# A change to a kernel

A Trainium2 kernel in raw Bass. Each change is traced through the code before it is run; then its result is given, and at the end why.

## The inputs

From the reference program:

~~~python
kernel_name = 'mk_decoder_preln_d2_seqx_r4_246d3b'
~~~

The reference program's inputs, by name, type and shape:

~~~text
x: float32 [4, 1024, 256]
ctx_1024: float32 [4, 77, 256]
fside_BxS2_0: float32 [4, 77]
mask_BxS2_bk0: bool [4, 77]
mask_BxS2_ff1: float32 [4, 77]
L0_attn_Wq: float32 [256, 256]
L0_attn_bq: float32 [256]
L0_attn_Wk: float32 [256, 256]
L0_attn_bk: float32 [256]
L0_attn_Wv: float32 [256, 256]
L0_attn_bv: float32 [256]
L0_attn_Wo: float32 [256, 256]
L0_attn_bo: float32 [256]
L0_attn_rel_W: float32 [3, 512]
L0_attn_rel_b: float32 [3]
L0_attn_logical_bias: float32 [16, 3]
L0_attn_gate_W: float32 [16, 256]
L0_attn_gate_b: float32 [16]
L0_xattn_Wq_w: float32 [256, 256]
L0_xattn_Wq_b: float32 [256]
L0_xattn_Wkv_w: float32 [512, 256]
L0_xattn_Wkv_b: float32 [512]
L0_xattn_out_w: float32 [256, 256]
L0_xattn_out_b: float32 [256]
L0_ffn_w_gate: float32 [1024, 256]
L0_ffn_w_up: float32 [1024, 256]
L0_ffn_w_down: float32 [256, 1024]
L1_attn_Wq: float32 [256, 1024]
L1_attn_Wk: float32 [256, 1024]
L1_attn_Wv: float32 [256, 1024]
L1_attn_Wb: float32 [256, 8]
L1_attn_Wa: float32 [256, 8]
L1_attn_A_log: float32 [8]
L1_attn_dt_bias: float32 [8]
L1_attn_Wg: float32 [256, 1024]
L1_attn_o_norm_w: float32 [128]
L1_attn_Wo: float32 [1024, 256]
L1_attn_W_fc: float32 [256, 1024]
L1_attn_W_proj: float32 [1024, 256]
L1_xattn_wq: float32 [256, 256]
L1_xattn_wk: float32 [256, 256]
L1_xattn_wv: float32 [256, 256]
L1_xattn_ln_gamma: float32 [256]
L1_xattn_ln_beta: float32 [256]
L1_xattn_dense_w: float32 [256, 256]
L1_xattn_dense_b: float32 [256]
L1_ffn_Wq: float32 [256, 256]
L1_ffn_Wk_c: float32 [256, 64]
L1_ffn_Wv_c: float32 [256, 64]
L1_ffn_Wk: float32 [64, 256]
L1_ffn_Wv: float32 [64, 256]
L1_ffn_Wo: float32 [256, 256]
L1_ffn_W_shared_in: float32 [256, 1024]
L1_ffn_W_shared_out: float32 [512, 256]
L1_ffn_W1_shared: float32 [256, 1024]
L1_ffn_W2_experts: float32 [8, 512, 256]
L1_ffn_Wg_gate: float32 [256, 2]
L1_ffn_We_gate: float32 [256, 8]
L1_ffn_group_bias: float32 [2]
L1_ffn_expert_bias: float32 [8]
L1_ffn_norm1_w: float32 [256]
L1_ffn_norm2_w: float32 [256]
~~~

## The kernel

This version passes the check below. Parts that the changes do not touch are left out, as marked.

~~~python
import numpy as np
from contextlib import ExitStack
import concourse.bass as bass
from concourse import mybir
F32 = mybir.dt.float32
BF16 = mybir.dt.bfloat16
ALU = mybir.AluOpType
ACT = mybir.ActivationFunctionType
AX = mybir.AxisListType
P = 128
B, S, D = 4, 1024, 256
T = B * S
TILES = T // P
TPB = S // P
KD = D // P
NH = 16
HD = D // NH
# ... lines 18 to 41 left out
    def sb(self, name, shape, dt=F32):
        return self.ctx.enter_context(self.nc.sbuf_tensor(f"{self.stage}_{name}", shape, dt))
# ... lines 44 to 52 left out
def rows_in(w):
    return w.rearrange("(c p) n -> p c n", p=P)
def stage_pre0(nc, d):
# ... lines 56 to 62 left out
    with ExitStack() as ctx:
        r = Room(nc, ctx, "pre0")
        ident = r.sb("ident", [P, P])
        wq, wk = r.sb("wq", [P, KD, D]), r.sb("wk", [P, KD, D])
        wrow = r.sb("wrow", [P, KD, NR])
        wlj, wri, wld = r.sb("wlj", [P, KD, 3]), r.sb("wri", [P, KD, 3]), r.sb("wld", [P, KD, 3])
        bq, bk = r.sb("bq", [P, KD]), r.sb("bk", [P, KD])
# ... lines 70 to 83 left out
        tp = [r.ps(f"tp{n}", [P, KD, P]) for n in range(2)]
# ... lines 85 to 92 left out
        def need(eng, name, value):
            if value > 0:
                eng.wait_ge(m[name], value)
        @block.sync
        def _(sp):
            def load(i):
                need(sp, "xn_done", (i - 1) * G)
                sp.dma_start(x[:, i % 2], d["x"][i * W:(i + 1) * W, :].rearrange("(s p) c -> p s c", p=P)).then_inc(m[f"x_in{i % 2}"], 16)
# ... lines 101 to 124 left out
            for i in range(GROUPS + 1):
                for n in range(4):
                    if i < GROUPS:
                        dst = d["q3"] if n < 2 else d["k3"]
# ... lines 129 to 152 left out
                pool.tensor_tensor(var[:], mv[:, i % 2, :, 1], eps[:], ALU.add).then_inc(m["va_done"], 1)
# ... lines 154 to 210 left out
            dve.tensor_scalar(bqs[:], bq[:], HD ** -0.5, None, ALU.mult).then_inc(m["consts"], 1)
# ... lines 212 to 220 left out
            dve.sem_inc(m["consts"], 1)
# ... lines 222 to 330 left out
def stage_attn0(nc, d):
    NB = S // P
    GR = 4
    ROWS = SPLIT * HD
# ... lines 335 to 341 left out
    with ExitStack() as ctx:
        r = Room(nc, ctx, "attn0")
        ident = r.sb("ident", [P, P])
        kt = r.sb("kt", [ROWS, NH, S], BF16)
        qt = r.sb("qt", [ROWS, 2, NH, P], BF16)
        vs = r.sb("vs", [P, NB, D])
        v32 = r.sb("v32", [P, NB, NH, 32])
# ... lines 349 to 359 left out
        sc = [r.ps(f"s{n}", [P, 2, 512]) for n in range(2)]
        tp = [r.ps(f"tp{n}", [P, 4, P]) for n in range(2)]
# ... lines 362 to 378 left out
        def need(eng, name, value):
            if not isinstance(value, int) or value > 0:
                eng.wait_ge(m[name], value)
# ... lines 382 to 384 left out
        def _(sp):
# ... lines 386 to 392 left out
            def keys(b, g):
                for slot in range(SPLIT):
                    sp.dma_start(kt[slot * HD:(slot + 1) * HD, g * GR:(g + 1) * GR],
                                 d["k3"][K_PART[slot], g * GR * HD:(g + 1) * GR * HD, bass.ds(b * S, S)]
                                 .rearrange("(h e) t -> e h t", e=HD)).then_inc(m[f"k_in{g}"], 16)
            def values(b):
                sp.dma_start(vs[:], d["v0"][bass.ds(b * S, S), :].rearrange("(n p) c -> p n c", p=P)).then_inc(m["v_in"], 16)
# ... lines 400 to 504 left out
        def _(act):
            act.preload_act_table_set("natural_log_exp_and_others")
            def relation(v, k, z, b, n):
# ... lines 508 to 513 left out
                c, sign, bias = ((0, 1.0, 0), (1, 1.0, 1), (0, -1.0, 3), (2, 1.0, 2))[n]
# ... lines 515 to 619 left out
def stage_mid0(nc, d):
    SK = 77
# ... lines 622 to 627 stand in the diff
        wo, wq, wk, wv = [r.sb(n, [P, KD, D]) for n in ("wo", "wq", "wk", "wv")]
        wx = r.sb("wx", [P, GR, D])
        bo, bx = r.sb("bo", [P, D]), r.sb("bx", [P, D])
        bq, bk, bks = r.sb("bq", [P, KD]), r.sb("bk", [P, KD]), r.sb("bks", [P, KD])
        bv = r.sb("bv", [SK, D])
        hm = r.sb("hm", [P, HH])
        cx, cxt = r.sb("cx", [SK, B, D]), r.sb("cxt", [P, KD, B * SK])
        kt = r.sb("kt", [P, KD, B, SK])
        kbd = r.sb("kbd", [P, B, KD, HH, SK])
        v32 = r.sb("v32", [SK, B, NH, 32])
        mski, mskf = r.sb("mski", [P, B * SK], mybir.dt.int32), r.sb("mskf", [P, B * SK])
        fb = r.sb("fb", [P, B, SK])
# ... lines 640 to 646 left out
        mx, sm = r.sb("mx", [P, 2, NH]), r.sb("sm", [P, 2, NH])
# ... lines 648 to 657 stand in the diff
        e = {n: [r.sem(f"{n}{z}") for z in range(4)] for n in ("in", "out")}
        block = ctx.enter_context(nc.Block())
        def need(eng, name, value):
            if value > 0:
                eng.wait_ge(m[name], value)
# ... lines 663 to 666 left out
        def _(sp):
            def load(t):
                z = t % 4
                need(sp, "at_mm", t - 3)
                need(sp, "x1_done", t - 3)
                sp.dma_start(a[:, z], d["attn"][t * P:(t + 1) * P, :]).then_inc(e["in"][z], 16)
                sp.dma_start(x[:, z], d["x"][t * P:(t + 1) * P, :]).then_inc(e["in"][z], 16)
            sp.dma_start(cx[:], d["ctx"].rearrange("(b k) c -> k b c", k=SK)).then_inc(m["ctx_in"], 16)
# ... lines 675 to 688 stand in the diff
            sp.wait_ge(m["zeroed"], 1)
# ... lines 690 to 698 stand in the diff
                t = tile(-1)
# ... lines 700 to 719 stand in the diff
                    pool.wait_ge(m["mx_done"], t + 1)
                    pool.tensor_tensor(pr[:, t % 4], pr[:, t % 4],
                                       mx[:, t % 2].rearrange("p (h o) -> p h o", o=1).to_broadcast([P, NH, SK]), ALU.subtract
                                       ).then_inc(m["sub_done"], 1)
                t = tile(1)
                if t is not None:
                    pool.wait_ge(m["rs_done"], t + 1)
# ... lines 727 to 730 left out
                if t is not None:
                    pool.wait_ge(m["mv_done"], t + 1)
                    need(pool, "xn_done", t - 3)
                    pool.tensor_tensor(var[:], mv[:, t % 4, 1:2], eps[:], ALU.add).then_inc(m["va_done"], 1)
                    pool.wait_ge(m["va_done"], t + 1)
                    pool.tensor_tensor(rstd[:, t % 4:t % 4 + 1], var[:], half[:], ALU.pow).then_inc(m["rstd_done"], 1)
                t = tile(6)
                if t is not None and t > 0:
# ... lines 739 to 769 stand in the diff
                    dve.tensor_scalar(xn[:, t % 2], x1[:, t % 4], mv[:, t % 4, 0:1], rstd[:, t % 4:t % 4 + 1], ALU.subtract, ALU.mult
                                      ).then_inc(m["xn_done"], 1)
                t = tile(2)
                if t is not None:
                    dve.wait_ge(m["fb_done"], 2 * t + 2)
                    need(dve, "sub_done", t - 1)
                    dve.reduce_max(mx[:, t % 2], pr[:, t % 4], AX.X).then_inc(m["mx_done"], 1)
                t = tile(1)
                if t is not None:
                    dve.wait_ge(m["exp_done"], t + 1)
                    need(dve, "pr_done", t - 1)
                    dve.reduce_sum(sm[:, t % 2], pr[:, t % 4], AX.X).then_inc(m["sum_done"], 1)
# ... lines 782 to 791 left out
                if t is not None:
# ... lines 793 to 796 left out
                    dve.bn_stats(st[:, t % 2], x1[:, t % 4]).then_inc(m["st_done"], 1)
                    dve.wait_ge(m["st_done"], t + 1)
# ... lines 799 to 808 stand in the diff
                    bias = fb[:, t // TPB:t // TPB + 1]
                    dve.tensor_tensor(pr[:, t % 4, 0:12].rearrange("p (g h) k -> p g h k", g=2),
                                      sc[:, 0:2, 0:6 * SK].rearrange("p g (h k) -> p g h k", k=SK),
# ... lines 812 to 828 stand in the diff
                    act.wait_ge(m["sub_done"], t + 1)
                    act.activation(pr[:, t % 4], pr[:, t % 4], ACT.Exp).then_inc(m["exp_done"], 1)
                t = tile(5)
                if t is not None:
# ... lines 833 to 838 stand in the diff
                    act.activation(pt[:, t % 2, k * HH:(k + 1) * HH], tp[0:SK], ACT.Copy).then_inc(m["pt_c"], 1)
# ... lines 840 to 842 left out
                if t is not None:
                    act.wait_ge(m["xt_mm"], t + 1)
                    need(act, "q_mm", t - 1)
                    act.activation(xt[:, t % 2], pb[:, 0:D], ACT.Copy).then_inc(m["xt_c"], 1)
                if tile(0) is not None:
# ... lines 848 to 853 stand in the diff
                        ins = act.activation(qt[:, t % 2, c * P:(c + 1) * P], pb[:, D + c * P:D + (c + 1) * P], ACT.Identity, bias=bq[:, c:c + 1])
                    ins.then_inc(m["qt_c"], 1)
                t = tile(0)
                if t is not None:
# ... lines 858 to 863 stand in the diff
            for c in range(KD):
# ... lines 865 to 883 stand in the diff
                    pe.wait_ge(m["v_done"], B)
                need(pe, "pt_c", 2 * t + k)
                for h in range(HH):
                    ins = pe.transpose(tp[0:SK, h], pr[:, t % 4, k * HH + h], ident[:])
                ins.then_inc(m["pt_mm"], 1)
            for tile in steps():
# ... lines 890 to 895 left out
                    ins.then_inc(m["at_mm"], 1)
# ... lines 897 to 902 stand in the diff
                        ins = pe.matmul(pc[:, 0:D], ot[:, t % 2, g], wx[:, g], start=g == 0, stop=g == GR - 1)
                    ins.then_inc(m["out_mm"], 1)
# ... lines 905 to 913 stand in the diff
                    need(pe, "qt_c", t)
                    for c in range(KD):
                        ins = pe.transpose(pb[:, c * P:(c + 1) * P], xn[:, t % 2, c * P:(c + 1) * P], ident[:])
                    ins.then_inc(m["xt_mm"], 1)
# ... lines 918 to 923 stand in the diff
                        for k in range(KD):
                            ins = pe.matmul(pb[:, D + c * P:D + (c + 1) * P], wq[:, k, c * P:(c + 1) * P], xt[:, t % 2, k * P:(k + 1) * P],
                                            start=k == 0, stop=k == KD - 1)
                    ins.then_inc(m["q_mm"], 1)
# ... lines 928 to 933 stand in the diff
                    for bank, at_col, c, h, n in ((0, 0, 0, 0, 6), (1, 0, 0, 6, 2), (1, 2, 1, 0, 4), (2, 0, 1, 4, 4)):
                        ins = pe.matmul(sc[:, bank, at_col * SK:(at_col + n) * SK], qt[:, t % 2, c * P:(c + 1) * P],
# ... lines 936 to 947 left out
def stage_ffn0(nc, d):
    INNER = 1024
    KI = INNER // P
    ROUND = 12582912.0
# ... lines 952 to 962 stand in the diff
        xn, xu, xqt = r.sb("xn", [P, 2, D]), r.sb("xu", [P, 2, D]), r.sb("xqt", [P, 2, KD, P], BF16)
        am, ainv, asc = [r.sb(n, [P, 4, 2]) for n in ("am", "ainv", "asc")]
        sx, sh = r.sb("sx", [P, 4, 2]), r.sb("sh", [P, 4, 1])
        hg, hh, hu = [r.sb(n, [P, 2, INNER]) for n in ("hg", "hh", "hu")]
        hqt = r.sb("hqt", [P, 2, KI, P], BF16)
# ... lines 968 to 979 stand in the diff
                eng.wait_ge(m[name], value)
# ... lines 981 to 984 left out
        def _(sp):
            def load(t):
                need(sp, "x3_done", t - 9)
                sp.dma_start(x[:, t % 10], d["x2"][t * P:(t + 1) * P, :]).then_inc(e["in"][t % 10], 16)
# ... lines 989 to 996 stand in the diff
                t = tile(-3)
                if t is not None and t >= 6:
                    load(t)
# ... lines 1000 to 1005 left out
# ... lines 1006 to 1012 stand in the diff
            for s, tile in steps():
                t = tile(1)
                if t is not None:
                    pool.wait_ge(m["rs_done"], t + 1)
                    need(pool, "xu_done", t - 1)
                    pool.tensor_scalar(xn[:, t % 2], x[:, t % 10], mv[:, t % 2, 0:1], rs[:, t % 2:t % 2 + 1], ALU.subtract, ALU.mult
                                       ).then_inc(m["xn_done"], 1)
                t = tile(2)
                if t is not None:
                    pool.wait_ge(m["xs_done"], t + 1)
                    need(pool, "xt_mm", t - 1)
                    pool.tensor_scalar(xu[:, t % 2], xn[:, t % 2], asc[:, t % 4, 0:1], ROUND, ALU.mult, ALU.add).then_inc(m["xu_done"], 1)
                t = tile(0)
                if t is not None:
                    pool.wait_ge(m["mv_done"], t + 1)
                    pool.tensor_tensor(va[:], mv[:, t % 2, 1:2], eps[:], ALU.add).then_inc(m["va_done"], 1)
                    pool.wait_ge(m["va_done"], t + 1)
                    need(pool, "xn_done", t - 1)
                    pool.tensor_tensor(rs[:, t % 2:t % 2 + 1], va[:], half[:], ALU.pow).then_inc(m["rs_done"], 1)
# ... lines 1032 to 1060 stand in the diff
                dve.wait_ge(m[inverse], t + 1)
                dve.reciprocal(asc[:, t % 4, k:k + 1], ainv[:, t % 4, k:k + 1]).then_inc(m[scale], 1)
            for s, tile in steps():
                t = tile(4)
                if t is not None:
                    dve.wait_ge(m["h_done"], t + 1)
                    need(dve, "sh_done", t - 3)
                    dve.tensor_reduce(am[:, t % 4, 1:2], hh[:, t % 2], AX.X, ALU.max, apply_absolute_value=True).then_inc(m["hm_done"], 1)
                u = tile(0)
                if u is not None:
                    dve.wait_ge(e["in"][u % 10], 16 * (u // 10) + 16)
                    dve.bn_stats(st[:, u % 2], x[:, u % 10]).then_inc(m["st_done"], 1)
# ... lines 1073 to 1079 left out
                if t is not None:
                    dve.wait_ge(m["xn_done"], t + 1)
                    need(dve, "sx_done", t - 3)
                    dve.tensor_reduce(am[:, t % 4, 0:1], xn[:, t % 2], AX.X, ALU.max, apply_absolute_value=True).then_inc(m["xm_done"], 1)
# ... lines 1084 to 1092 left out
                if t is not None:
                    dve.wait_ge(m["out_mm"], t + 1)
                    dve.wait_ge(m["sh_done"], t + 1)
# ... lines 1096 to 1117 stand in the diff
                    act.wait_ge(m["sx_done"], t + 1)
                    act.wait_ge(m["g_mm"], t + 1)
                    need(act, "h_done", t - 1)
                    act.activation(two(hg[:, t % 2]), pg[:], ACT.Silu, scale=sx[:, t % 4, 0:1]).then_inc(m["g_c"], 1)
# ... lines 1122 to 1128 left out
                if t is not None:
                    act.wait_ge(m["xt_mm"], t + 1)
                    need(act, "u_mm", t - 1)
                    act.activation(xqt[:, t % 2], px[:], ACT.Identity, bias=rnd[:]).then_inc(m["xt_c"], 1)
                t = tile(4)
                if t is not None:
# ... lines 1135 to 1162 stand in the diff
                    ins.then_inc(m["u_mm"], 1)
# ... lines 1164 to 1170 stand in the diff
                    ins.then_inc(m["ht_mm"], 1)
# ... lines 1172 to 1178 stand in the diff
                    ins.then_inc(m["out_mm"], 1)
# ... lines 1180 to 1186 stand in the diff
                    ins.then_inc(m["xt_mm"], 1)
# ... lines 1188 to 1190 left out
def stage_gdn_in(nc, d):
    NC = 3 * GD // 512
    with ExitStack() as ctx:
        r = Room(nc, ctx, "gin")
        ident = r.sb("ident", [P, P])
# ... lines 1196 to 1207 left out
        tp = [r.ps(f"tp{z}", [P, KD, P]) for z in range(2)]
# ... lines 1209 to 1221 left out
        def _(sp):
# ... lines 1223 to 1226 left out
            def load(p):
                for z in range(2):
                    hold(sp, r.passed, e["free"][z], p + 1)
                    sp.dma_start(x[:, z], d["x3"][bass.ds((p * 2 + z) * P, P), :]).then_inc(e["in"][z], 16)
# ... lines 1231 to 1356 left out
def stage_gdn_core(nc, d):
    HG = 4
    NG = GH // HG
    C = P
# ... lines 1361 to 1363 left out
    with ExitStack() as ctx:
        r = Room(nc, ctx, "core")
        ident = r.sb("ident", [P, P])
# ... lines 1367 to 1382 left out
        t64, x6 = r.sb("t64", [P, GH, 64]), r.sb("x6", [P, GH, 64])
        uf = r.sb("uf", [P, 2, GH, C])
        rr, dl = r.sb("rr", [P, GH, DK]), r.sb("dl", [P, GH, DK])
        st, sd = r.sb("S", [P, GH, DK]), r.sb("Sd", [P, GH, DK])
        o = r.sb("o", [P, 2, GH, DK])
        pa, pk, po = [[r.ps(f"p{a}{g}", [P, HG, C]) for g in range(2)] for a in "ako"]
# ... lines 1389 to 1399 left out
        def need(eng, name, value):
            if not isinstance(value, int) or value > 0:
                eng.wait_ge(m[name], value)
# ... lines 1403 to 1535 left out
        def _(act):
# ... lines 1537 to 1549 left out
            for c, q, a, x in steps(act):
                def keys(k):
                    y = x + 2
                    need(act, "tr_done", a * 4 + k + 1)
                    if k == 0:
                        need(act, "ktq_done", a - 1)
                    act.activation(kqt[:, y % 2, 2 * k:2 * k + 2].rearrange("p h b t -> p (h b) t"), pa[k % 2][:], ACT.Copy
                                   ).then_inc(m["kq_c"], 1)
# ... lines 1558 to 1892 left out
def stage_gdn_out(nc, d):
    FF = 1024
    KF = FF // P
    PAIRS = TILES // 2
    with ExitStack() as ctx:
        r = Room(nc, ctx, "gout")
        ident = r.sb("ident", [P, P])
        wg, wfc = r.sb("wg", [P, KD, GD]), r.sb("wfc", [P, KD, FF])
        wo, wp = r.sb("wo", [P, GH, D]), r.sb("wp", [P, KF, D])
# ... lines 1902 to 1926 left out
        def need(eng, name, value):
            if value > 0:
                eng.wait_ge(m[name], value)
# ... lines 1930 to 1987 left out
                    pool.tensor_tensor(va[:], mv[:, n, :, 1], eps[:, 0], ALU.add).then_inc(m["va_done"], 1)
                    pool.wait_ge(m["va_done"], p + 1)
                    need(pool, "xin_done", 2 * (p - 1))
                    pool.tensor_tensor(rs[:, n], va[:], half[:, 0:2], ALU.pow).then_inc(m["rs_done"], 1)
# ... lines 1992 to 2060 left out
                        dve.tensor_tensor(xm[:, p % 2, z], xin[:, p % 2, z], rows[z][:, 0:D], ALU.add).then_inc(m["xm_done"], 1)
# ... lines 2062 to 2226 left out
def stage_lin(nc, d):
    SK = 77
# ... lines 2229 to 2233 left out
        ident = r.sb("ident", [P, P])
        wq, wk, wv, wd = [r.sb(n, [P, KD, D]) for n in ("wq", "wk", "wv", "wd")]
# ... lines 2236 to 2240 left out
        cxt, kvr = r.sb("cxt", [P, KD, B * SK]), r.sb("kvr", [SK, B, 2, D])
# ... lines 2242 to 2252 left out
        y, z_, src = r.sb("y", [P, 2, D]), r.sb("z", [P, 4, D]), r.sb("src", [P, 4, D])
        px, pn, pt = [r.ps(n, [P, 512]) for n in ("px", "pn", "pt")]
        pq = [r.ps(f"pq{n}", [P, 512]) for n in range(2)]
        pa = r.ps("pa", [P, 512])
        py = [r.ps(f"py{n}", [P, 512]) for n in range(2)]
# ... lines 2258 to 2263 left out
        def need(eng, name, value):
            if value > 0:
                eng.wait_ge(m[name], value)
# ... lines 2267 to 2273 left out
            def load(t):
                need(sp, "xn_done", t - 3)
                sp.dma_start(x[:, t % 4], d["x4"][t * P:(t + 1) * P, :]).then_inc(e["x_in"][t % 4], 16)
# ... lines 2277 to 2350 left out
                pool.tensor_tensor(va[:], mv[:, s % 3, :, 1], eps[:], ALU.add).then_inc(m["va_done"], 1)
                pool.wait_ge(m["va_done"], s + 1)
                need(pool, "nm_done", s - 2)
                need(pool, "xn_done", tiles_at(s - 2, 1))
# ... lines 2355 to 2357 left out
                pool.tensor_tensor(rs[:, s % 3], va[:], half[:, 0:4], ALU.pow).then_inc(m["rs_done"], 1)
# ... lines 2359 to 2593 left out
def stage_pre1(nc, d):
    G = 4
    W = G * P
    DC = D // 4
# ... lines 2598 to 2602 left out
        ident = r.sb("ident", [P, P])
        wq = [r.sb(f"wq{n}", [P, KD, D]) for n in range(2)]
        wc = r.sb("wc", [P, KD, 2 * DC])
        wk = [r.sb(f"wk{n}", [DC, D]) for n in range(2)]
        wv = r.sb("wv", [2 * DC, D])
# ... lines 2608 to 2615 left out
        tp = [r.ps(f"tp{n}", [P, KD, P]) for n in range(2)]
# ... lines 2617 to 2623 left out
        def need(eng, name, value):
            if value > 0:
                eng.wait_ge(m[name], value)
        @block.sync
        def _(sp):
            def load(i):
                need(sp, "tp_done", (i - 1) * G)
                sp.dma_start(x[:, i % 2], d["src1"][i * W:(i + 1) * W, :].rearrange("(s p) c -> p s c", p=P)).then_inc(m[f"x_in{i % 2}"], 16)
# ... lines 2632 to 2772 left out
            def values(i, s):
                need(pe, "row_done", i * G + s)
                pe.matmul(rowp[:], kvc[DC:, i % 3, s * P:(s + 1) * P], wv[DC:], start=True, stop=True).then_inc(m["row_mm"], 1)
# ... lines 2776 to 2795 left out
def stage_attn1(nc, d):
    NB = S // P
# ... lines 2798 to 2801 left out
    ROWS = SPLIT * HD
# ... lines 2803 to 2807 left out
    with ExitStack() as ctx:
        r = Room(nc, ctx, "attn1")
        ident = r.sb("ident", [P, P])
        kt = [r.sb(f"kt{n}", [ROWS + 3, GR, S], BF16) for n in range(2)]
        qt = [r.sb(f"qt{n}", [ROWS + 3, GR, W], BF16) for n in range(4)]
        vs = r.sb("vs", [P, NB, GC])
        v32 = [r.sb(f"v32_{n}", [P, NB, GR, 32]) for n in range(2)]
# ... lines 2815 to 2921 left out
        def _(pool):
# ... lines 2923 to 2926 left out
            def values(v, w):
                pause(pool, "vs_in", (v * 2 + w // 2) * 16 + 16)
                pool.tensor_copy(v32[w // 2 % 2][:, :, :, 0:HD], vs[:].rearrange("p n (h e) -> p n h e", e=HD)).then_inc(m["v_ready"], 1)
# ... lines 2930 to 3080 left out
def stage_moe(nc, d):
# ... lines 3082 to 3087 left out
    ROUND = 12582912.0
# ... lines 3089 to 3093 left out
    with ExitStack() as ctx:
        r = Room(nc, ctx, "moe")
        ident = r.sb("ident", [P, P])
        wo = r.sb("wo", [P, KD, D])
# ... lines 3098 to 3103 left out
        upper, ones = r.sb("upper", [P, P]), r.sb("ones", [P, P])
# ... lines 3105 to 3107 left out
        a, src = r.sb("a", [P, 2, 2, D]), r.sb("src", [P, 2, 2, D])
# ... lines 3109 to 3145 left out
        def need(eng, name, value):
            if value > 0:
                eng.wait_ge(m[name], value)
# ... lines 3149 to 3244 left out
                pool.tensor_tensor(rs[:, p % 2], va[:, p % 2], half[:], ALU.pow).then_inc(m["rs_done"], 1)
# ... lines 3246 to 3299 left out
                dve.tensor_tensor(flat(xs[:, p % 2]), flat(src[:, p % 2]), wop[:], ALU.add).then_inc(m["xs_done"], 1)
# ... lines 3301 to 3653 left out
SCRATCH = {
    "q3": ((3, D, T), BF16), "k3": ((3, D, T), BF16), "v0": ((T, D), F32), "aux": ((T, 4 + 3 * NH), F32),
    "ljd": ((3, T), F32), "attn": ((T, D), F32),
    "x1": ((T, D), F32), "x2": ((T, D), F32), "x3": ((T, D), F32), "x4": ((T, D), F32), "x5": ((T, D), F32),
    "qkv": ((T, 3 * GD), F32), "ab": ((T, 2 * GH), F32), "o": ((T, GD), F32),
    "alr": ((TILES * GH, P), F32), "gar": ((TILES * GH, P), F32),
    "src1": ((T, D), F32), "q1": ((3, B * D, S), BF16), "k1": ((3, B * D, S), BF16), "v1": ((4 * T, D // 4), F32),
# ... lines 3661 to 3667 stand in the diff
    out = {"ident": np.eye(P, dtype=np.float32)}
    out["head_mask"] = np.repeat(np.eye(NH // 2, dtype=np.float32), HD, axis=0)
# ... lines 3670 to 3723 left out
~~~

## The check

Each version is built for the chip and then run in the instruction-level simulator with its race detector on. The run must end, and the outputs must be finite and agree with the reference within bounds. A version can fail by a data race, a semaphore race, a deadlock, NaN or inf, wrong values, a read of memory that it has not written, or a refusal by the build. The simulator fills memory that was never written with NaN and refuses most reads of bytes that still belong to an earlier tile.

## Change 1, to the kernel above

~~~diff
--- before.py
+++ after.py
@@ -622,6 +622,8 @@
     GR = 4
     HH = NH // 2
     AHEAD = 5
+    WIDE = 2048
+    ROUND = 12582912.0
     with ExitStack() as ctx:
         r = Room(nc, ctx, "mid0")
         ident = r.sb("ident", [P, P])
@@ -648,10 +650,15 @@
         pt = r.sb("pt", [SK, 2, NH, P])
         ot = r.sb("ot", [P, 2, GR, P])
         x2 = r.sb("x2", [P, 4, D])
+        wf = [r.sb(f"wf{n}", [P, WIDE]) for n in range(3)]
+        wt = [r.sb(f"wt{n}", [P, WIDE], BF16) for n in range(3)]
+        wsum, wall = r.sb("wsum", [P, 3]), r.sb("wall", [P, P, 3])
+        wscale, winv, rnd = r.sb("wscale", [P, 3]), r.sb("winv", [P, 3]), r.sb("rnd", [P, 1])
         sc = r.ps("sc", [P, 3, 512])
         tp = r.ps("tp", [P, HH, P])
         pa, pb, pc = [r.ps(n, [P, 512]) for n in ("pa", "pb", "pc")]
-        names = ("w_in wx_in zeroed bks_done ctx_in ctx_t ctx_c kv_mm kt_c kbd_done v_done msk fb_in "
+        names = ("wf_in0 wf_in1 wf_in2 abs_done wsum_out wall_in wtot_done wm_done ws_done wi_done clip_done add_done wt_done wt_out rnd_done "
+                 "wo_in bk_in bx_in hm_in wv_in w_in wx_in zeroed bks_done ctx_in ctx_t ctx_c kv_mm kt_c kbd_done v_done msk fb_in "
                  "at_mm at_c wo_mm xb_done x1_done st_done mv_done x1b_done va_done rstd_done xn_done xt_mm xt_c q_mm qt_c sc_mm fb_done "
                  "mx_done sub_done exp_done sum_done rs_done pr_done pt_mm pt_c pv_mm ot_c out_mm x2_done")
         m = {n: r.sem(n) for n in names.split()}
@@ -675,14 +682,16 @@
             for dst, src in ((ident[:], d["ident"]), (wk[:], rows_in(d["L0_xattn_Wkv_wT"][:, 0:D]))):
                 sp.dma_start(dst, src).then_inc(m["ctx_in"], 16)
             load(0)
-            for dst, src in (
-                (wo[:], rows_in(d["L0_attn_WoT"])), (bk[:], d["L0_xattn_Wkv_b_cols"][:, 0:KD]), (hm[:], d["head_mask"]),
-                (bo[:], d["L0_attn_bo"].partition_broadcast(P)),
-                (wv[:], rows_in(d["L0_xattn_Wkv_wT"][:, D:2 * D])), (bv[:], d["L0_xattn_Wkv_b"][D:2 * D].partition_broadcast(SK)),
-                (wq[:], rows_in(d["L0_xattn_Wq_wT"])),
-                (bx[:], d["L0_xattn_out_b"].partition_broadcast(P)), (bq[:], d["L0_xattn_Wq_b_cols"]),
+            for dst, src, name in (
+                (wo[:], rows_in(d["L0_attn_WoT"]), "wo_in"), (bo[:], d["L0_attn_bo"].partition_broadcast(P), "wo_in"),
+                (bk[:], d["L0_xattn_Wkv_b_cols"][:, 0:KD], "bk_in"), (bx[:], d["L0_xattn_out_b"].partition_broadcast(P), "bx_in"),
+                (hm[:], d["head_mask"], "hm_in"),
+                (wv[:], rows_in(d["L0_xattn_Wkv_wT"][:, D:2 * D]), "wv_in"),
+                (bv[:], d["L0_xattn_Wkv_b"][D:2 * D].partition_broadcast(SK), "wv_in"),
+                (wq[:], rows_in(d["L0_xattn_Wq_wT"]), "w_in"), (bq[:], d["L0_xattn_Wq_b_cols"], "w_in"),
             ):
-                sp.dma_start(dst, src).then_inc(m["w_in"], 16)
+                sp.dma_start(dst, src).then_inc(m[name], 16)
+            load(1)
             sp.dma_start(mski[:], d["mask_words"].rearrange("b k -> (b k)").partition_broadcast(P)).then_inc(m["fb_in"], 16)
             sp.dma_start(fb[:].rearrange("p b k -> p (b k)"), d["fside_BxS2_0"].rearrange("b k -> (b k)").partition_broadcast(P)
                          ).then_inc(m["fb_in"], 16)
@@ -690,9 +699,19 @@
             wxd = d["L0_xattn_out_wT"].rearrange("(g a e) n -> a e g n", g=GR, e=HD)
             for h in range(GR):
                 sp.dma_start(wx[32 * h:32 * h + HD], wxd[h]).then_inc(m["wx_in"], 16)
-            for t in range(1, 4):
+            for t in range(2, 4):
                 load(t)
+            for n, w in enumerate(("L0_ffn_w_gateT", "L0_ffn_w_upT", "L0_ffn_w_downT")):
+                sp.dma_start(wf[n][:].rearrange("p (c n) -> p c n", c=KD if n < 2 else WIDE // D), rows_in(d[w])).then_inc(m[f"wf_in{n}"], 16)
             for tile in steps():
+                t = tile(0)
+                if t in (16, 17, 18):
+                    n = t - 16
+                    sp.wait_ge(m["wt_done"], n + 1)
+                    sp.dma_start(d["wt"][n], wt[n][:]).then_inc(m["wt_out"], 16)
+                    if n == 0:
+                        sp.wait_ge(m["wi_done"], 1)
+                        sp.dma_start(d["winv"], winv[:]).then_inc(m["wt_out"], 16)
                 t = tile(8)
                 if t is not None and t >= 4:
                     load(t)
@@ -700,20 +719,22 @@
                 if t is not None:
                     sp.wait_ge(m["x2_done"], t + 1)
                     sp.dma_start(d["x2"][t * P:(t + 1) * P, :], x2[:, t % 4]).then_inc(e["out"][t % 4], 16)
+            sp.wait_ge(m["wt_out"], 64)
             for z in range(4):
                 sp.wait_ge(e["out"][z], 16 * TILES // 4)
         @block.gpsimd
         def _(pool):
             pool.memset(eps[:], 1e-5)
+            pool.memset(rnd[:], -ROUND).then_inc(m["rnd_done"], 1)
             pool.memset(half[:], -0.5)
             pool.memset(wx[:], 0.0).then_inc(m["zeroed"], 1)
-            pool.memset(v32[:], 0.0).then_inc(m["zeroed"], 1)
-            pool.wait_ge(m["zeroed"], 2)
-            pool.wait_ge(m["w_in"], 16 * 9)
+            pool.wait_ge(m["zeroed"], 1)
+            pool.wait_ge(m["wo_in"], 32)
             def add_bias(t):
                 pool.wait_ge(e["in"][t % 4], 32 * (t // 4) + 32)
                 pool.tensor_tensor(x[:, t % 4], x[:, t % 4], bo[:], ALU.add).then_inc(m["xb_done"], 1)
             add_bias(0)
+            pool.memset(v32[:], 0.0).then_inc(m["zeroed"], 1)
             for tile in steps():
                 t = tile(2)
                 if t is not None:
@@ -739,31 +760,51 @@
                     add_bias(t)
         @block.vector
         def _(dve):
-            dve.wait_ge(m["w_in"], 16 * 9)
+            dve.wait_ge(m["bk_in"], 16)
             dve.tensor_scalar(bks[:], bk[:], HD ** -0.5, None, ALU.mult).then_inc(m["bks_done"], 1)
-            dve.wait_ge(m["fb_in"], 32)
-            dve.tensor_scalar(mskf[:], mski[:], 1.0, None, ALU.min).then_inc(m["msk"], 1)
-            dve.wait_ge(m["msk"], 1)
-            dve.tensor_scalar(mskf[:], mskf[:], 1.0, 1e30, ALU.subtract, ALU.mult).then_inc(m["msk"], 1)
-            dve.wait_ge(m["msk"], 2)
-            dve.tensor_tensor(fb[:].rearrange("p b k -> p (b k)"), fb[:].rearrange("p b k -> p (b k)"), mskf[:], ALU.add).then_inc(m["msk"], 1)
-            dve.wait_ge(m["kt_c"], KD)
+            def mask():
+                dve.wait_ge(m["fb_in"], 32)
+                dve.tensor_scalar(mskf[:], mski[:], 1.0, None, ALU.min).then_inc(m["msk"], 1)
+                dve.wait_ge(m["msk"], 1)
+                dve.tensor_scalar(mskf[:], mskf[:], 1.0, 1e30, ALU.subtract, ALU.mult).then_inc(m["msk"], 1)
+                dve.wait_ge(m["msk"], 2)
+                dve.tensor_tensor(fb[:].rearrange("p b k -> p (b k)"), fb[:].rearrange("p b k -> p (b k)"), mskf[:], ALU.add).then_inc(m["msk"], 1)
             def keys(b):
+                if b == 0:
+                    dve.wait_ge(m["kt_c"], KD)
+                    dve.wait_ge(m["hm_in"], 16)
                 for c in range(KD):
                     dve.tensor_tensor(kbd[:, b, c], kt[:, c, b:b + 1].to_broadcast([P, HH, SK]),
                                       hm[:].rearrange("p (h o) -> p h o", o=1).to_broadcast([P, HH, SK]), ALU.mult
                                       ).then_inc(m["kbd_done"], 1)
             def values():
                 dve.wait_ge(m["zeroed"], 2)
+                dve.wait_ge(m["wv_in"], 32)
                 dve.wait_ge(m["kv_mm"], 2)
                 for b in range(B):
                     dve.tensor_tensor(v32[:, b, :, 0:HD], tp[0:SK, 2 * b:2 * b + 2].rearrange("k a (h e) -> k (a h) e", e=HD),
                                       bv[:].rearrange("k (h e) -> k h e", e=HD), ALU.add).then_inc(m["v_done"], 1)
-            keys(0)
-            values()
-            dve.wait_ge(m["msk"], 3)
+            def round_weights(t):
+                if t == 8:
+                    dve.wait_ge(m["wall_in"], 16)
+                    dve.reduce_sum(wscale[:], wall[:].rearrange("p q n -> p n q"), AX.X).then_inc(m["wtot_done"], 1)
+                    dve.wait_ge(m["wtot_done"], 1)
+                    dve.tensor_scalar(wscale[:], wscale[:], 1.0 / (P * WIDE), 1e-5, ALU.mult, ALU.max).then_inc(m["wm_done"], 1)
+                    dve.wait_ge(m["wm_done"], 1)
+                    dve.reciprocal(wscale[:], wscale[:]).then_inc(m["ws_done"], 1)
+                    dve.wait_ge(m["ws_done"], 1)
+                    dve.reciprocal(winv[:], wscale[:]).then_inc(m["wi_done"], 1)
+                if t in (9, 10, 11):
+                    n = t - 9
+                    dve.tensor_scalar(wf[n][:], wf[n][:], wscale[:, n:n + 1], 1.0, ALU.mult, ALU.min).then_inc(m["clip_done"], 1)
+                if t in (12, 13, 14):
+                    n = t - 12
+                    dve.wait_ge(m["clip_done"], n + 1)
+                    dve.tensor_scalar(wf[n][:], wf[n][:], -1.0, ROUND, ALU.max, ALU.add).then_inc(m["add_done"], 1)
             for tile in steps():
                 t = tile(4)
+                if t == 0:
+                    keys(0)
                 if t is not None:
                     dve.wait_ge(m["rstd_done"], t + 1)
                     need(dve, "xt_mm", t - 1)
@@ -799,10 +840,15 @@
                     need(dve, "xn_done", t - 3)
                     dve.bn_aggr(mv[:, t % 4], st[:, t % 2]).then_inc(m["mv_done"], 1)
                     need(dve, "x2_done", t - 7)
+                    need(dve, "bx_in", 16 if t == 0 else 0)
                     dve.tensor_tensor(x1b[:, t % 8], x1[:, t % 4], bx[:], ALU.add).then_inc(m["x1b_done"], 1)
-                    if t % TPB == 0 and t // TPB + 1 < B:
+                    if t % TPB == 1 and t // TPB + 1 < B:
                         keys(t // TPB + 1)
+                    if t == 1:
+                        mask()
                 t = tile(3)
+                if t == 0:
+                    dve.wait_ge(m["msk"], 3)
                 if t is not None:
                     dve.wait_ge(m["sc_mm"], t + 1)
                     need(dve, "pt_mm", 2 * (t - 3))
@@ -812,17 +858,41 @@
                                       bias.rearrange("p (o q) k -> p o q k", o=1).to_broadcast([P, 2, 6, SK]), ALU.add).then_inc(m["fb_done"], 1)
                     dve.tensor_tensor(pr[:, t % 4, 12:16], sc[:, 2, 0:4 * SK].rearrange("p (h k) -> p h k", k=SK), bias.to_broadcast([P, 4, SK]), ALU.add
                                       ).then_inc(m["fb_done"], 1)
+                if t == 0:
+                    values()
+                t = tile(0)
+                if t is not None:
+                    round_weights(t)
         @block.scalar
         def _(act):
-            act.wait_ge(m["w_in"], 16 * 9)
-            act.wait_ge(m["bks_done"], 1)
-            act.wait_ge(m["ctx_t"], 1)
-            for c in range(KD):
-                act.activation(cxt[:, c], sc[:, c, 0:B * SK], ACT.Copy).then_inc(m["ctx_c"], 1)
-            act.wait_ge(m["kv_mm"], 1)
-            for c in range(KD):
-                act.activation(kt[:, c].rearrange("p b k -> p (b k)"), sc[:, c, 0:B * SK], ACT.Identity, bias=bks[:, c:c + 1],
-                               scale=HD ** -0.5).then_inc(m["kt_c"], 1)
+            def contexts():
+                act.wait_ge(m["ctx_t"], 1)
+                for c in range(KD):
+                    act.activation(cxt[:, c], sc[:, c, 0:B * SK], ACT.Copy).then_inc(m["ctx_c"], 1)
+            def keys():
+                act.wait_ge(m["bks_done"], 1)
+                act.wait_ge(m["kv_mm"], 1)
+                for c in range(KD):
+                    act.activation(kt[:, c].rearrange("p b k -> p (b k)"), sc[:, c, 0:B * SK], ACT.Identity, bias=bks[:, c:c + 1],
+                                   scale=HD ** -0.5).then_inc(m["kt_c"], 1)
+            def round_weights(t):
+                if t < 3:
+                    act.wait_ge(m[f"wf_in{t}"], 16)
+                    act.activation(wt[t][:], wf[t][:], ACT.Abs, accum_out=wsum[:, t:t + 1]).then_inc(m["abs_done"], 1)
+                if t == 4:
+                    act.wait_ge(m["abs_done"], 3)
+                    act.dma_start(d["wsum"], wsum[:]).then_inc(m["wsum_out"], 16)
+                if t == 5:
+                    act.wait_ge(m["wsum_out"], 16)
+                    act.dma_start(wall[:].rearrange("p q n -> p (q n)"), d["wsum"].rearrange("q n -> (q n)").partition_broadcast(P)
+                                  ).then_inc(m["wall_in"], 16)
+                if t in (13, 14, 15):
+                    n = t - 13
+                    if n == 0:
+                        act.wait_ge(m["rnd_done"], 1)
+                    act.wait_ge(m["add_done"], n + 1)
+                    act.activation(wt[n][:], wf[n][:], ACT.Identity, bias=rnd[:]).then_inc(m["wt_done"], 1)
+            contexts()
             for tile in steps():
                 t = tile(1)
                 if t is not None:
@@ -833,6 +903,8 @@
                     act.wait_ge(m["at_mm"], t + 1)
                     need(act, "wo_mm", t - 1)
                     act.activation(at[:, t % 2], pa[:, 0:D], ACT.Copy).then_inc(m["at_c"], 1)
+                if t == 0:
+                    keys()
                 def weights_copy(t, k):
                     act.wait_ge(m["pt_mm"], 2 * t + k + 1)
                     need(act, "pv_mm", t - 1)
@@ -848,6 +920,8 @@
                     weights_copy(tile(0), 1)
                 t = tile(4)
                 if t is not None:
+                    if t == 0:
+                        act.wait_ge(m["w_in"], 32)
                     act.wait_ge(m["q_mm"], t + 1)
                     need(act, "sc_mm", t - 1)
                     for c in range(KD):
@@ -858,6 +932,7 @@
                     act.wait_ge(m["pv_mm"], t + 1)
                     need(act, "out_mm", t - 1)
                     act.activation(ot[:, t % 2].rearrange("p g n -> p (g n)"), pc[:], ACT.Copy).then_inc(m["ot_c"], 1)
+                    round_weights(t)
         @block.tensor
         def _(pe):
             pe.wait_ge(m["ctx_in"], 48)
@@ -865,19 +940,19 @@
                 for b in range(B):
                     ins = pe.transpose(sc[:, c, b * SK:(b + 1) * SK], cx[:, b, c * P:(c + 1) * P], ident[0:SK, 0:SK])
             ins.then_inc(m["ctx_t"], 1)
-            pe.wait_ge(m["w_in"], 16 * 9)
-            pe.wait_ge(m["ctx_c"], KD)
-            for c in range(KD):
-                for k in range(KD):
-                    ins = pe.matmul(sc[:, c, 0:B * SK], wk[:, k, c * P:(c + 1) * P], cxt[:, k], start=k == 0, stop=k == KD - 1)
-            ins.then_inc(m["kv_mm"], 1)
-            for b in range(B):
-                for k in range(KD):
-                    ins = pe.matmul(tp[0:SK, 2 * b:2 * b + 2].rearrange("k a n -> k (a n)"), cxt[:, k, b * SK:(b + 1) * SK], wv[:, k],
-                                    start=k == 0, stop=k == KD - 1)
-            ins.then_inc(m["kv_mm"], 1)
-            pe.wait_ge(m["kt_c"], KD)
-            pe.wait_ge(m["wx_in"], 64)
+            def context_keys():
+                pe.wait_ge(m["ctx_c"], KD)
+                for c in range(KD):
+                    for k in range(KD):
+                        ins = pe.matmul(sc[:, c, 0:B * SK], wk[:, k, c * P:(c + 1) * P], cxt[:, k], start=k == 0, stop=k == KD - 1)
+                ins.then_inc(m["kv_mm"], 1)
+            def context_values():
+                pe.wait_ge(m["wv_in"], 32)
+                for b in range(B):
+                    for k in range(KD):
+                        ins = pe.matmul(tp[0:SK, 2 * b:2 * b + 2].rearrange("k a n -> k (a n)"), cxt[:, k, b * SK:(b + 1) * SK], wv[:, k],
+                                        start=k == 0, stop=k == KD - 1)
+                ins.then_inc(m["kv_mm"], 1)
             def turn(t, k):
                 if k == 0:
                     pe.wait_ge(m["pr_done"], t + 1)
@@ -897,6 +972,8 @@
                 if tile(0) is not None:
                     turn(tile(0), 0)
                 t = tile(-1)
+                if t == 0:
+                    pe.wait_ge(m["wx_in"], 64)
                 if t is not None:
                     pe.wait_ge(m["ot_c"], t + 1)
                     for g in range(GR):
@@ -905,9 +982,13 @@
                 t = tile(5)
                 if t is not None:
                     pe.wait_ge(m["at_c"], t + 1)
+                    if t == 0:
+                        pe.wait_ge(m["wo_in"], 32)
                     for k in range(KD):
                         ins = pe.matmul(pa[:, D:2 * D], at[:, t % 2, k * P:(k + 1) * P], wo[:, k], start=k == 0, stop=k == KD - 1)
                     ins.then_inc(m["wo_mm"], 1)
+                if t == 0:
+                    context_keys()
                 t = tile(4)
                 if t is not None:
                     pe.wait_ge(m["xn_done"], t + 1)
@@ -918,6 +999,9 @@
                 if tile(0) is not None:
                     turn(tile(0), 1)
                 t = tile(4)
+                if t == 0:
+                    context_values()
+                    pe.wait_ge(m["w_in"], 32)
                 if t is not None:
                     pe.wait_ge(m["xt_c"], t + 1)
                     for c in range(KD):
@@ -928,6 +1012,8 @@
                 t = tile(3)
                 if t is not None:
                     b = t // TPB
+                    if t == 0:
+                        pe.wait_ge(m["kt_c"], KD)
                     pe.wait_ge(m["qt_c"], t + 1)
                     pe.wait_ge(m["kbd_done"], KD * b + KD)
                     need(pe, "fb_done", 2 * t)
@@ -952,11 +1038,9 @@
     LAST = TILES + 6
     with ExitStack() as ctx:
         r = Room(nc, ctx, "ffn0")
-        ident, ones = r.sb("ident", [P, P]), r.sb("ones", [P, P])
-        wf = [r.sb(f"wf{n}", [P, 2 * INNER]) for n in range(3)]
+        ident = r.sb("ident", [P, P])
         wt = [r.sb(f"wt{n}", [P, 2 * INNER], BF16) for n in range(3)]
-        wabs = r.sb("wabs", [P, 2 * INNER])
-        wsum, wscale, winv = r.sb("wsum", [P, 3]), r.sb("wscale", [P, 3]), r.sb("winv", [P, 3])
+        winv = r.sb("winv", [P, 3])
         rnd, half, eps = r.sb("rnd", [P, 1]), r.sb("half", [P, 1]), r.sb("eps", [P, 1])
         x = r.sb("x", [P, 10, D])
         st, mv, va, rs = r.sb("st", [P, 2, 6]), r.sb("mv", [P, 2, 2]), r.sb("va", [P, 1]), r.sb("rs", [P, 2])
@@ -968,12 +1052,11 @@
         x3 = r.sb("x3", [P, 4, D])
         pg, pu, ph = [r.ps(n, [P, 2, 512]) for n in ("pg", "pu", "ph")]
         px, po = r.ps("px", [P, KD, P]), r.ps("po", [P, 512])
-        names = ("consts id_in w_in0 w_in1 w_in2 abs_done tot_mm ws_done wr_done wi_done clip_done add_done wt_done st_done mv_done va_done rs_done xn_done xm_done xi_done xs_done "
+        names = ("consts id_in w_in0 w_in1 w_in2 wi_in st_done mv_done va_done rs_done xn_done xm_done xi_done xs_done "
                  "xu_done sx_done xt_mm xt_c g_mm u_mm g_c h_done hm_done hi_done hs_done hu_done sh_done ht_mm ht_c out_mm x3_done")
         m = {n: r.sem(n) for n in names.split()}
         e = {n: [r.sem(f"{n}{k}") for k in range(10 if n == "in" else 4)] for n in ("in", "out")}
         block = ctx.enter_context(nc.Block())
-        totals = (po[:, 0:1], px[:, 0, 0:1], ph[:, 0, 0:1])
         two = lambda v: v.rearrange("p (c n) -> p c n", c=2)
         def need(eng, name, value):
             if value > 0:
@@ -989,8 +1072,9 @@
             load(0)
             load(1)
             sp.dma_start(ident[:], d["ident"]).then_inc(m["id_in"], 16)
-            for n, w in enumerate(("L0_ffn_w_gateT", "L0_ffn_w_upT", "L0_ffn_w_downT")):
-                sp.dma_start(wf[n][:].rearrange("p (c n) -> p c n", c=KD if n < 2 else KI), rows_in(d[w])).then_inc(m[f"w_in{n}"], 16)
+            sp.dma_start(winv[:], d["winv"]).then_inc(m["wi_in"], 16)
+            for n in range(3):
+                sp.dma_start(wt[n][:], d["wt"][n]).then_inc(m[f"w_in{n}"], 16)
             for t in range(2, 6):
                 load(t)
             for s, tile in steps():
@@ -1006,7 +1090,6 @@
         @block.gpsimd
         def _(pool):
             pool.memset(eps[:], 1e-5)
-            pool.memset(ones[:], 1.0)
             pool.memset(rnd[:], -ROUND)
             pool.memset(half[:], -0.5).then_inc(m["consts"], 1)
             pool.wait_ge(m["consts"], 1)
@@ -1032,29 +1115,17 @@
                 t = tile(2)
                 if t is not None:
                     if t == 0:
-                        pool.wait_ge(m["wi_done"], 2)
+                        pool.wait_ge(m["wi_in"], 16)
                     need(pool, "h_done", t - 3)
                     pool.tensor_scalar(sx[:, t % 4], winv[:, 0:2], ainv[:, t % 4, 0:1], None, ALU.mult).then_inc(m["sx_done"], 1)
                 t = tile(5)
                 if t is not None:
-                    if t == 0:
-                        pool.wait_ge(m["wi_done"], 3)
                     pool.wait_ge(m["hi_done"], t + 1)
                     need(pool, "x3_done", t - 3)
                     pool.tensor_tensor(sh[:, t % 4], winv[:, 2:3], ainv[:, t % 4, 1:2], ALU.mult).then_inc(m["sh_done"], 1)
         @block.vector
         def _(dve):
             dve.wait_ge(m["consts"], 1)
-            def quantise_weights(n):
-                dve.wait_ge(m["tot_mm"], n + 1)
-                dve.tensor_scalar(wscale[:, n:n + 1], totals[n], 1.0 / (D * INNER), 1e-5, ALU.mult, ALU.max).then_inc(m["ws_done"], 1)
-                dve.wait_ge(m["ws_done"], n + 1)
-                dve.reciprocal(wscale[:, n:n + 1], wscale[:, n:n + 1]).then_inc(m["wr_done"], 1)
-                dve.wait_ge(m["wr_done"], n + 1)
-                dve.reciprocal(winv[:, n:n + 1], wscale[:, n:n + 1]).then_inc(m["wi_done"], 1)
-                dve.tensor_scalar(wf[n][:], wf[n][:], wscale[:, n:n + 1], 1.0, ALU.mult, ALU.min).then_inc(m["clip_done"], 1)
-                dve.wait_ge(m["clip_done"], n + 1)
-                dve.tensor_scalar(wf[n][:], wf[n][:], -1.0, ROUND, ALU.max, ALU.add).then_inc(m["add_done"], 1)
             def scales(t, k, found, inverse, scale):
                 dve.wait_ge(m[found], t + 1)
                 dve.tensor_scalar(ainv[:, t % 4, k:k + 1], am[:, t % 4, k:k + 1], 1e-5, 1.0 / 127.0, ALU.max, ALU.mult).then_inc(m[inverse], 1)
@@ -1096,22 +1167,10 @@
                     if t >= 4:
                         dve.wait_ge(e["out"][t % 4], 16 * (t // 4))
                     dve.scalar_tensor_tensor(x3[:, t % 4], po[:, 0:D], sh[:, t % 4], x[:, t % 10], ALU.mult, ALU.add).then_inc(m["x3_done"], 1)
-                if s < 3:
-                    quantise_weights(s)
         @block.scalar
         def _(act):
-            def absolute(n):
-                act.wait_ge(m[f"w_in{n}"], 16)
-                act.activation(wabs[:], wf[n][:], ACT.Abs, accum_out=wsum[:, n:n + 1]).then_inc(m["abs_done"], 1)
-            def levels(n):
-                act.wait_ge(m["add_done"], n + 1)
-                act.activation(wt[n][:], wf[n][:], ACT.Identity, bias=rnd[:]).then_inc(m["wt_done"], 1)
+            act.preload_act_table_set("silu_and_others")
             act.wait_ge(m["consts"], 1)
-            for n in range(3):
-                absolute(n)
-                act.wait_ge(m["abs_done"], n + 1)
-            levels(0)
-            levels(1)
             for s, tile in steps():
                 t = tile(3)
                 if t is not None:
@@ -1135,28 +1194,23 @@
                     act.wait_ge(m["hs_done"], t + 1)
                     need(act, "ht_mm", t - 1)
                     act.activation(hu[:, t % 2], hh[:, t % 2], ACT.Copy, bias=ROUND, scale=asc[:, t % 4, 1:2]).then_inc(m["hu_done"], 1)
-                if s == 2:
-                    levels(2)
         @block.tensor
         def _(pe):
             wg, wu = [two(wt[n][:]) for n in range(2)]
             wd = wt[2][:].rearrange("p (c n) -> p c n", c=KI)
-            pe.wait_ge(m["consts"], 1)
-            for n in range(3):
-                pe.wait_ge(m["abs_done"], n + 1)
-                pe.matmul(totals[n], ones[:], wsum[:, n:n + 1], start=True, stop=True).then_inc(m["tot_mm"], 1)
             pe.wait_ge(m["id_in"], 16)
             for s, tile in steps():
                 t = tile(3)
                 if t is not None:
                     pe.wait_ge(m["xt_c"], t + 1)
-                    need(pe, "wt_done", 2 if t == 0 else 0)
+                    need(pe, "w_in0", 16 if t == 0 else 0)
                     need(pe, "g_c", t)
                     for n in range(2):
                         for k in range(KD):
                             ins = pe.matmul(pg[:, n], xqt[:, t % 2, k], wg[:, k, n * 512:(n + 1) * 512], start=k == 0, stop=k == KD - 1)
                     ins.then_inc(m["g_mm"], 1)
                     need(pe, "h_done", t)
+                    need(pe, "w_in1", 16 if t == 0 else 0)
                     for n in range(2):
                         for k in range(KD):
                             ins = pe.matmul(pu[:, n], xqt[:, t % 2, k], wu[:, k, n * 512:(n + 1) * 512], start=k == 0, stop=k == KD - 1)
@@ -1164,7 +1218,6 @@
                 t = tile(5)
                 if t is not None:
                     pe.wait_ge(m["hu_done"], t + 1)
-                    need(pe, "ws_done", 3 if t == 0 else 0)
                     need(pe, "ht_c", t)
                     for c in range(KI):
                         ins = pe.transpose(ph[:, c // 4, c % 4 * P:(c % 4 + 1) * P], hu[:, t % 2, c * P:(c + 1) * P], ident[:])
@@ -1172,7 +1225,7 @@
                 t = tile(6)
                 if t is not None:
                     pe.wait_ge(m["ht_c"], t + 1)
-                    need(pe, "wt_done", 3 if t == 0 else 0)
+                    need(pe, "w_in2", 16 if t == 0 else 0)
                     need(pe, "x3_done", t)
                     for k in range(KI):
                         ins = pe.matmul(po[:, 0:D], hqt[:, t % 2, k], wd[:, k], start=k == 0, stop=k == KI - 1)
@@ -1180,7 +1233,6 @@
                 t = tile(2)
                 if t is not None:
                     pe.wait_ge(m["xu_done"], t + 1)
-                    need(pe, "ws_done", 2 if t == 0 else 0)
                     need(pe, "xt_c", t)
                     for c in range(KD):
                         ins = pe.transpose(px[:, c], xu[:, t % 2, c * P:(c + 1) * P], ident[:])
@@ -3661,7 +3713,7 @@
     "mx1": ((3 * 2 * NH, 16, P), BF16), "at1": ((4 * T, D // 4), F32),
     "latt": ((B * NH, S, HD), F32),
     "hid_s": ((2 * SORTED, 512), F32), "y_s0": ((SLOTS * P, D), F32), "y_s1": ((SLOTS * P, D), F32),
-    "x6": ((T, D), F32),
+    "wt": ((3, P, 2048), BF16), "winv": ((P, 3), F32), "wsum": ((P, 3), F32), "x6": ((T, D), F32),
 }
 def layout(inputs):
     a = {k: np.asarray(v) for k, v in inputs.items()}
~~~

### Trace

1. Hunks in order.
- mid0 constants `WIDE = 2048`, `ROUND`.
- mid0 SBUF: `wf[0..2]` fp32 [128,2048], `wt[0..2]` bf16, `wsum`, `wall` [128,128,3], `wscale`, `winv`, `rnd`; new semaphores.
- SP: `w_in` split into `wo_in`, `bk_in`, `bx_in`, `hm_in`, `wv_in`, `w_in`; `load(1)` earlier; `wf` loads; stores of `wt[n]`, `winv` on `wt_out`; final wait 64.
- Pool: `rnd` memset; `v32` memset moved after `add_bias(0)`; waits `zeroed` 1, `wo_in` 32.
- DVE: `mask`, `keys`, `values` moved into the loop; `round_weights` added.
- ACT: `contexts`, `keys`, `round_weights` (Abs, two DMAs, Identity).
- PE: `context_keys`, `context_values` moved into the loop; per-weight waits.
- ffn0: quantisation removed; `wt`, `winv` loaded from DRAM; table preload; `w_in0..2`, `wi_in` waits.
- SCRATCH gains `wt`, `winv`, `wsum`.

2. Split semaphores. `wo_in` gets two DMAs, waited at 32 by Pool and PE. `wv_in` two, waited at 32. `w_in` two (`wq`, `bq`), waited at 32 by PE and ACT. `bk_in`, `bx_in`, `hm_in` one each, waited at 16. Every wait is at the full count. `wt_out` gets three `wt` stores plus `winv`, 64, matching the final wait. `load(0)` and `load(1)` use `e["in"][0]` and `e["in"][1]`.

3. Pool. `eps`, `rnd`, `half`, `wx` memsets precede `pool.wait_ge(m["zeroed"], 1)`; the increment rides on the `wx` memset, after `eps` and `half`. `v32` is zeroed later with the second increment, and DVE `values()` waits `zeroed` 2. SP waits `zeroed` 1, which only the `wx` memset can give first.

4. PSUM `sc`. PE transposes the context into banks 0 and 1, ACT `contexts()` copies them (`ctx_c`), `context_keys()` waits `ctx_c` KD and overwrites, ACT `keys()` waits `kv_mm` 1 and increments `kt_c`, and the first score matmul waits `kt_c` KD. The chain is whole. Deadlock test: `tile(5)` reaches 0 one step before `tile(4)`. In that step ACT copies `at`, then `keys()` waits on `kv_mm`; PE issues the `wo` matmul after `at_c` 1, then `context_keys()`, needing only `ctx_c` from the prologue. No cycle.

5. PSUM `tp`. `context_values()` runs at `tile(4) == 0`; DVE `values()` at `tile(3) == 0` waits `kv_mm` 2; `turn` waits `v_done` B before its transposes, four steps later for `tile(0) == 0`. `cxt` is covered by PE's earlier `ctx_c` wait. Ordered.

6. DVE `keys` and `mask`. `keys(0)` sits at `tile(4) == 0` behind `kt_c` and `hm_in`. `keys(b+1)` moves to t = 1, 9, 17, giving `kbd_done` 4, 6, 8 in order after `keys(0)`, if this block is the `tile(5)` block: its `t = tile(...)` line is left out. With tile 5, t = 1 falls in the step where `tile(4) == 0`, after `keys(0)`; `mask()` runs in that step, and `msk` 3 is awaited a step later at `tile(3) == 0`. `rstd` must exist before `tile(4)` at the head of the step, which fits tile 5. PE needs `kbd_done` 4 only at t = 8.

7. Sum of absolute weights. ACT at t = 0, 1, 2 waits `wf_in{t}`, writes `wt[t]` as scrap and `wsum[:, t]`. At t = 4 it waits `abs_done` 3 and stores `wsum` to DRAM; at t = 5 it waits `wsum_out` 16 and loads the broadcast, 384 contiguous elements per partition, into `wall`. DVE at t = 8 waits `wall_in` 16 and reduces over q through the view `p n q`. The divisor `P * WIDE` = 262144 equals the old `D * INNER`. Both DMAs are plain fp32 copies from ACT, legal on HWDGE.

8. `wscale` chain on DVE. `wtot_done`, `wm_done`, `ws_done` each get a wait of 1 before the next reader. The clip at t = 9 reads `wscale` after DVE's `ws_done` wait. It writes `wf[n]` in place; ACT's Abs read of `wf[n]` is ordered through `abs_done` 3, the `wsum` store, `wsum_out`, the `wall` load and `wall_in`. The same chain orders the `wf` DMA writes before DVE's read. The question is whether the detector follows order through DMA issue and completion; each link is a wait on a full count, which the Trainium skill, "DMA: Bandwidth & Descriptors", names as the ordering a kernel has.

9. Rounding. t = 12, 13, 14 wait `clip_done` 1, 2, 3. ACT at t = 13, 14, 15 waits `add_done` 1, 2, 3 and `rnd_done` 1, then overwrites `wt[n]`. The earlier Abs write to `wt[n]` is closed by ACT's own `abs_done` 3 wait. Values are ROUND + {-1, 0, 1} minus ROUND, exact in bf16. DVE's t = 12 precedes ACT's t = 13 by a step, so no cycle.

10. Abs writes of `wsum`. The old code waited `abs_done` after each Abs because all wrote `wabs`; now outputs and accumulator columns are disjoint. Whether `accum_out` starts from zero is a builder matter; the call form is unchanged and the Trainium skill does not say.

11. SP stores. At `tile(0)` = 16 SP waits `wt_done` 1 before `load(24)`. ACT's t = 13 needs only tiles up to about 18, loaded in earlier steps. `winv` waits `wi_done` 1. All four complete before the stage ends by `wt_out` 64.

12. Removed PE waits. `wx_in` 64 returns at `tile(-1) == 0`; `wq` at `tile(4) == 0`; `wk` and `ident` stay under `ctx_in` 48; `wo` at `tile(5) == 0`. ACT's `bks` read waits `bks_done`. `bx` is read after `bx_in`.

13. ffn0. `winv` is read on Pool at `tile(2)`, t = 0, after `wi_in` 16; the `tile(5)` read comes later on the same engine. Does `sx` still wait for `ainv`? The removed `wi_done` 2 was a DVE increment, but only at t = 0; t ≥ 1 never had it. In this block no wait on `xi_done` stands, but the `xu` block earlier in the step, also `tile(2)`, waits `xs_done` t + 1, which follows `xi_done` in `scales`. `wg`, `wu`, `wd` wait `w_in0`, `w_in1`, `w_in2`. The `ws_done` waits guarded `totals` in `px`, `ph`, `po`, which are gone. `rnd`, read by ACT, is under `consts`. The set name `silu_and_others` cannot be confirmed: the Trainium skill does not say; the pattern matches its listed sets.

14. Space and semaphores. mid0 grows by 24576 + 12288 + 1536 bytes and small change per partition, about 38 KiB; lines 640 to 646 are left out, so no total. The printed tiles come to about 50 KiB, and `pr` about 20 KiB, far from 208 KiB. Twenty new semaphores bring the stage to about 70, under the 256 on the core, of which some are reserved; ffn0 loses some.

15. Weighing. No certain fault appears in the printed lines. Residual risks are the table set name at build, and the unseen tile offset in step 6. The riskiest new access is DVE's in-place write of `wf[n]` against ACT's Abs read, closed by `dve.wait_ge(m["wall_in"], 16)` at the end of the chain from `abs_done`. The forecast is a pass.

Verdict before the run: it passes the check (chance of passing: 66 in 100).

### Result

The version passed the check. It also gave the right result on a Trainium2 chip.

## Why change 1 passed

A near version failed with a data race:

~~~text
RaceCondition: Single-core race (core 0)
READ(mid0_bx) without proper synchronization with prior op WRITE(mid0_bx) that updates mid0_w_in to 16, but this READ only waited on mid0_w_in >= 0 since its last clear or decrement (64 increments before that are not counted). The prior op is SDMA packets on HWDGE queue of SP (qSPDynamicHW) engines 0,1,2,3,4,5,6,7,8,9,10,11,12,13,14,15 (#462 on engine 0).
Prior Instruction I-16137 :  SP DMACopy out=[dt.float32@mid0_bx_set:[[256, 128], [1, 256]]] in=[dt.float32@in_L0_xattn_out_b_set:[[0, 128], [1, 256]]] queue=qSPDynamicHW mode=Copy oob_is_err=True cce_op=AluOpType.bypass single_packet=False ant_dge_precooked=True  update:S[mid0_w_in]+=16
[cut]
~~~

From that version to this one (the hunks that bear on the fault; 2 others are left out):

~~~diff
--- before.py
+++ after.py
@@ -659,5 +659,5 @@
         pa, pb, pc = [r.ps(n, [P, 512]) for n in ("pa", "pb", "pc")]
         names = ("wf_in0 wf_in1 wf_in2 abs_done wsum_out wall_in wtot_done wm_done ws_done wi_done clip_done add_done wt_done wt_out rnd_done "
-                 "wo_in bk_in wv_in w_in wx_in zeroed bks_done ctx_in ctx_t ctx_c kv_mm kt_c kbd_done v_done msk fb_in "
+                 "wo_in bk_in bx_in hm_in wv_in w_in wx_in zeroed bks_done ctx_in ctx_t ctx_c kv_mm kt_c kbd_done v_done msk fb_in "
                  "at_mm at_c wo_mm xb_done x1_done st_done mv_done x1b_done va_done rstd_done xn_done xt_mm xt_c q_mm qt_c sc_mm fb_done "
                  "mx_done sub_done exp_done sum_done rs_done pr_done pt_mm pt_c pv_mm ot_c out_mm x2_done")
@@ -685,6 +685,6 @@
             for dst, src, name in (
                 (wo[:], rows_in(d["L0_attn_WoT"]), "wo_in"), (bo[:], d["L0_attn_bo"].partition_broadcast(P), "wo_in"),
-                (bk[:], d["L0_xattn_Wkv_b_cols"][:, 0:KD], "bk_in"), (bx[:], d["L0_xattn_out_b"].partition_broadcast(P), "w_in"),
-                (hm[:], d["head_mask"], "w_in"),
+                (bk[:], d["L0_xattn_Wkv_b_cols"][:, 0:KD], "bk_in"), (bx[:], d["L0_xattn_out_b"].partition_broadcast(P), "bx_in"),
+                (hm[:], d["head_mask"], "hm_in"),
                 (wv[:], rows_in(d["L0_xattn_Wkv_wT"][:, D:2 * D]), "wv_in"),
                 (bv[:], d["L0_xattn_Wkv_b"][D:2 * D].partition_broadcast(SK), "wv_in"),
@@ -773,5 +773,5 @@
                 if b == 0:
                     dve.wait_ge(m["kt_c"], KD)
-                    dve.wait_ge(m["w_in"], 64)
+                    dve.wait_ge(m["hm_in"], 16)
                 for c in range(KD):
                     dve.tensor_tensor(kbd[:, b, c], kt[:, c, b:b + 1].to_broadcast([P, HH, SK]),
@@ -841,4 +841,5 @@
                     dve.bn_aggr(mv[:, t % 4], st[:, t % 2]).then_inc(m["mv_done"], 1)
                     need(dve, "x2_done", t - 7)
+                    need(dve, "bx_in", 16 if t == 0 else 0)
                     dve.tensor_tensor(x1b[:, t % 8], x1[:, t % 4], bx[:], ALU.add).then_inc(m["x1b_done"], 1)
                     if t % TPB == 1 and t // TPB + 1 < B:
~~~

The change removes the single `dve.wait_ge(m["w_in"], 16 * 9)` at the head of DVE's program, which covered all nine loads, so each first read needs a wait that covers its load. The exposed read is `bx[:]` in `dve.tensor_tensor(x1b[:, t % 8], x1[:, t % 4], bx[:], ALU.add)`. It is kept right by `need(dve, "bx_in", 16 if t == 0 else 0)`, directly before it. `bx_in` counts one DMA, so 16 is its full count, and later trips follow on the same engine.

In the near version `bx` was loaded on `w_in`. The DVE wait on that semaphore was `dve.wait_ge(m["w_in"], 64)` inside `keys(0)`, called when `tile(4)` is 0. The message reports a read of `mid0_bx` that waited only on `mid0_w_in >= 0`, against the load I-16137. The reader is cut from the message, but it is likely the `x1b` add for t = 0, the only printed read of `bx` in this stage. That add therefore issues before `keys(0)`, with no wait on the load.

The rule comes from the Trainium skill, "DMA: Bandwidth & Descriptors": a DMA's data is known to have landed only once its full semaphore increment has arrived. The passing version also gave the right result on a chip; no chip run of the near version is shown.

The trace in hindsight. Steps 2 and 12 decided it: `bx_in` is awaited at its full 16 before `bx` is read. Step 15 ranked the `wf[n]` chain riskiest, but the near version broke at `bx`.

Step 14 is false: "The printed tiles come to about 50 KiB". The printed mid0 tiles from before the change sum to 81384 bytes per partition, 79.5 KiB. With the 38440 new bytes, the version still builds.

Steps 6 (tile offset), 10 (`accum_out` start), 13 (`silu_and_others`) and 14 (`pr` shape) rested on left-out lines or guesses. The pass settles the set name, the space and the ordering chain of step 8. The race message supports step 6: this block reaches t = 0 before `keys(0)`.

To carry over. When one prologue wait over many loads is split into waits inside a skewed pipeline loop, find the first read of each loaded buffer on each engine in step order. Check that a full-count wait on that load precedes the read, since a wait in a block that reaches t = 0 in a later step does not cover it.
